# A change to a kernel

A Trainium2 kernel in raw Bass. Each change is traced through the code before it is run; then its result is given, and at the end why.

## The inputs

From the reference program:

~~~python
kernel_name = 'mk_flamingo_gated_d2_seqx_r4_040c79'
~~~

The reference program's inputs, by name, type and shape:

~~~text
x: float32 [2, 1024, 256]
ctx_768: float32 [2, 154, 192]
g_xattn: float32 [2]
g_ffn: float32 [2]
L0_xattn_Wq: float32 [256, 1024]
L0_xattn_Wk: float32 [192, 1024]
L0_xattn_Wv: float32 [192, 1024]
L0_xattn_Wo: float32 [1024, 256]
L0_xattn_bo: float32 [256]
L0_ffn_W1: float32 [8, 256, 1024]
L0_ffn_b1: float32 [8, 1024]
L0_ffn_W2: float32 [8, 512, 256]
L0_ffn_b2: float32 [8, 256]
L0_ffn_Wr: float32 [256, 8]
L0_ffn_br: float32 [8]
L1_xattn_Wq: float32 [256, 1024]
L1_xattn_Wk: float32 [192, 1024]
L1_xattn_Wv: float32 [192, 1024]
L1_xattn_Wout: float32 [1024, 256]
L1_xattn_bout: float32 [256]
L1_ffn_cn_w1: float32 [256, 256]
L1_ffn_cn_b1: float32 [256]
L1_ffn_cn_w2: float32 [256, 128]
L1_ffn_cn_b2: float32 [128]
L1_ffn_cn_w3: float32 [128, 64]
L1_ffn_cn_b3: float32 [64]
L1_ffn_cn_w4: float32 [64, 1]
L1_ffn_cn_b4: float32 [1]
L1_ffn_gc_w1: float32 [256, 128]
L1_ffn_gc_b1: float32 [128]
L1_ffn_gc_w2: float32 [128, 64]
L1_ffn_gc_b2: float32 [64]
L1_ffn_gc_w3: float32 [64, 1]
L1_ffn_gc_b3: float32 [1]
L1_ffn_adaptive_range: float32 [1]
~~~

## The kernel

This version passes the check below. Parts that the changes do not touch are left out, as marked.

~~~python
from contextlib import ExitStack
import numpy as np
import concourse.bass as bass
from concourse import mybir
F32 = mybir.dt.float32
F32R = mybir.dt.float32r
U32 = mybir.dt.uint32
ALU = mybir.AluOpType
ACT = mybir.ActivationFunctionType
AX = mybir.AxisListType
P = 128
EPS = 1e-5
class Attention:
    def __init__(self, index, heads_per_step, keys, remainder_width, scale, bodies):
        self.index = index
# ... lines 16 to 26 left out
def flamingo(nc, t_in, out):
    B, S, D = t_in["x"].shape
    T = B * S
    NT = T // P
    DK = D // P
    _, NKEY, DC = t_in["ctx_768"].shape
    CK = DC // 2
    KEYS = B * NKEY
    INNER = t_in["L0_xattn_Wq"].shape[1]
    NC = INNER // P
    E, _, H2 = t_in["L0_ffn_W1"].shape
    H = H2 // 2
# ... lines 39 to 45 left out
    STEPS = 4 * NT
    TOP = 2
    SLOTS = (TOP * T + E * (P - 1)) // P
    assert SLOTS % 2 == 1
    with ExitStack() as ctx:
        def sb(name, shape, dt=F32):
            return ctx.enter_context(nc.sbuf_tensor(name, shape, dt))
        sems = {}
        def sem(name):
            if name not in sems:
                sems[name] = ctx.enter_context(nc.semaphore(name))
            return sems[name]
        banks = ctx.enter_context(nc.psum_tensor("banks", [P, 8, 512], F32))
        x = sb("x", [P, NT, D])
        ident = sb("ident", [P, P])
        gates = sb("gates", [P, 4])
        stats = sb("stats", [P, NT, 6])
        mean_var = sb("mean_var", [P, NT, 2])
        moments = sb("moments", [P, 4, 2])
        loop_stats = sb("loop_stats", [P, 4, 6])
        zero_eps = sb("zero_eps", [P, 2])
        table = sb("table", [P, 3])
        minus_half = sb("minus_half", [P, NT])
        rstd = sb("rstd", [P, NT])
        xn = sb("xn", [P, D])
        x_biased = sb("x_biased", [P, 2, D])
        xT = sb("xT", [P, 2, DK, P])
# ... lines 73 to 81 stand in the diff
            with ExitStack() as place:
                if offset:
                    place.enter_context(nc.sbuf_tensor("before_" + "_".join(shapes), [P, offset], F32))
# ... lines 85 to 90 stand in the diff
            def __init__(self, name, size):
                self.buffer, self.at = sb(name, [P, size]), 0
            def part(self, n, pattern="p n -> p n", rows=P, dt=F32, **dims):
                view = self.buffer[0:rows, self.at:self.at + n]
                self.at += n
                if dt != F32:
                    view = view.bitcast(dt)
                return view.rearrange(pattern, **dims) if dims else view
        A_SIZE = 2 * NC * 308 + 2 * NC * 3 * P + 6 * 640 + 4 * NC * P
        Wo_high, = split_parts(NC * KW, Wo_high=[P, NC, D])
        K_high, = split_parts(2 * NC * 308 + NC * 3 * P, K_high=[P, NC, KW])
        oT0_high, = split_parts(A_SIZE - 2 * NC * P, oT0_high=[P, 2, NC, P])
        q_high, q_low = split_parts(A_SIZE - 4 * NC * P, q_high=[P, 2, NC, P], q_low=[P, 2, NC, P])
        reg_a = Region("region_a", A_SIZE)
        K0 = reg_a.part(2 * NC * 308, "p (b c n) -> p b c n", b=2, c=NC)
        V = reg_a.part(2 * NC * 3 * P, "p (b c i n) -> p b c i n", b=2, c=NC, i=3)
        probs = reg_a.part(2 * 640, "p (r n) -> p r n", r=2)
        normed = reg_a.part(2 * 640, "p (r n) -> p r n", r=2)
        probsT = reg_a.part(2 * 640, "p (r n) -> p r n", r=2)
        q = reg_a.part(2 * NC * P, "p (r c n) -> p r c n", r=2, c=NC)
        oT = reg_a.part(2 * NC * P, "p (r c n) -> p r c n", r=2, c=NC)
        ctx_rem = oT.rearrange("p r c n -> p (r c n)")[0:CK, 0:4 * P].rearrange("p (k b n) -> p k b n", k=2, b=2)
        ctx_rows = probsT.rearrange("p r n -> p (r n)")[:, 0:3 * DC].rearrange("p (r d) -> p r d", r=3)
        K1 = K0.rearrange("p b c n -> p (b c n)")[:, 0:NC * KW].rearrange("p (c n) -> p c n", c=NC)
        reg_a.at = 0
        b1 = reg_a.part(E * H2, "p (e n) -> p e n", e=E)
        W2 = reg_a.part(E * HK * D, "p (e k n) -> p e k n", e=E, k=HK)
        b2 = reg_a.part(E * D, "p (e n) -> p e n", e=E)
        reg_a.at = 0
        h1T = reg_a.part(NB * 2 * BLK, "p (j m n) -> p j m n", j=NB, m=2)
        h2T = reg_a.part(NB * BLK, "p (j n) -> p j n", j=NB)
        h3T = reg_a.part(NB * BLK, "p (j n) -> p j n", j=NB)
# ... lines 123 to 128 stand in the diff
        reg_b = Region("region_b", 8704)
        Wk = reg_b.part(2 * INNER, "p (k n) -> p k n", rows=CK, k=2)
        Wv = reg_b.part(2 * INNER, "p (k n) -> p k n", rows=CK, k=2)
        Wq = reg_b.part(DK * INNER, "p (k n) -> p k n", k=DK)
        Wo = reg_b.part(NC * D, "p (c n) -> p c n", c=NC)
        reg_b.at = 0
        xn_all = reg_b.part(NT * D, "p (t d) -> p t d", t=NT)
        xg = reg_b.part(2 * D, "p (r d) -> p r d", r=2)
        xgT = reg_b.part(2 * D, "p (r k n) -> p r k n", r=2, k=DK)
        y_slot = reg_b.part(2 * D, "p (r d) -> p r d", r=2)
        a_act = reg_b.part(2 * H, "p (r n) -> p r n", r=2)
        g_act = reg_b.part(2 * H, "p (r n) -> p r n", r=2)
        xeT = reg_b.buffer[:, reg_b.at - 4 * H:reg_b.at - 4 * H + 4 * D].rearrange("p (r k n) -> p r k n", r=4, k=DK)
        actT = reg_b.part(2 * H, "p (r k n) -> p r k n", r=2, k=HK)
        F16 = mybir.dt.float16
        reg_b.at = NT * D
        in_row = reg_b.part(TOP * NT * P // 2, "p (q m) -> p q m", dt=F16, q=TOP * NT)
        numbered = reg_b.part(TOP * NT * SLOTS // 2, "p (q j) -> p q j", dt=F16, q=TOP * NT)
        in_tile = reg_b.part(TOP * NT * SLOTS, "p (q j) -> p q j", q=TOP * NT)
        reg_b.at = 6 * INNER + NC * D
        iota_s = reg_b.part(SLOTS)
        slot_start = reg_b.part(SLOTS)
        iota_row = reg_b.part(P)
        token_id = reg_b.part(NT)
        iota_row16 = reg_b.part(P // 2, dt=F16)
        at = [0]
        def late(n, pattern="p n -> p n", rows=P, **dims):
            view = w1_region[0:rows, at[0]:at[0] + n]
# ... lines 157 to 163 stand in the diff
        cb1, cb2, cb3, cb4 = late(2), late(1), late(1, rows=64), late(1)
        gw1 = late(DK * 128, "p (k n) -> p k n", k=DK)
        gw2, gw3 = late(64), late(1, rows=64)
        gb1, gb2, gb3 = late(1), late(1, rows=64), late(1)
        reach = late(1)
        gw3_wide = late(P, rows=64)
        mean_sb = late(4, "p (k b) -> p k b", k=DK)
        g1, g2, g3 = late(2), late(2, rows=64), late(2)
        half_b4, half_gb3 = late(1), late(1)
        slope = late(2)
        level = late(4, "p (q b) -> p q b", q=2)
        level_part = late(2)
        block_sum = late(DK * NB, "p (k j) -> p k j", k=DK)
        mean_sum = late(4, "p (k b) -> p k b", k=DK)
# ... lines 178 to 184 stand in the diff
        top = sb("top", [P, NT, 8])
        top_at = sb("top_at", [P, NT, 8], U32)
        top_atf = sb("top_atf", [P, NT, TOP])
        chosen = sb("chosen", [P, TOP, NT, E])
        either = sb("either", [P, NT, E])
        totals = sb("totals", [P, NT, E])
        upto = sb("upto", [P, NT, E])
        place = sb("place", [P, NT, E])
        place_i = sb("place_i", [P, NT, E])
        slot_f = sb("slot_f", [P, TOP, NT])
        slot = sb("slot", [P, TOP, NT], U32)
        slot_now = sb("slot_now", [P, 2, TOP], U32)
        weight = sb("weight", [P, 4, NT])
        tiles_cmp = sb("tiles_cmp", [P, E, NT])
        tiles_of = sb("tiles_of", [P, E])
        tiles_end = sb("tiles_end", [P, E])
        tiles_base = sb("tiles_base", [P, E])
        iota_e = sb("iota_e", [P, E])
        iota_t = sb("iota_t", [P, NT])
# ... lines 204 to 210 left out
        xn_rows = nc.dram_tensor("xn_rows", [T, D], F32, kind="Internal").ap()
        y_slots = nc.dram_tensor("y_slots", [SLOTS * P, D], F32, kind="Internal").ap()
# ... lines 213 to 219 left out
        kmean = sb("kmean", [P, NC])
        scores = banks[:, 0:4, :].rearrange("p (r u) n -> p r u n", r=2)
        probsT_ps = banks[:, 4:6, :].rearrange("p u n -> p (u n)")
        o_ps = banks[:, 6, :]
        misc_ps = banks[:, 7, :]
# ... lines 225 to 238 left out
        def kv_units(L):
            units = [("k", c, 0) for c in range(NC)]
# ... lines 241 to 248 left out
        def kv_bank(n):
            return banks[:, n % 4] if n < NC else banks[:, 4 + (n - NC) % 3]
        def pe_kv(pe, L, kinds):
            base = KV0 * L.index
            pe.wait_ge(sem("wk_in"), 16 * (L.index + 1))
            for n, (kind, a, half) in enumerate(kv_units(L)):
                if kind not in kinds:
                    continue
                if n == NC:
                    pe.wait_ge(sem("wv_in"), 16 * (L.index + 1))
                    pe.wait_ge(sem("rem_ready"), 2)
                if n >= (4 if n < NC else NC + 3):
                    pe.wait_ge(sem("kv_sb"), base + n - (3 if n < NC else 2))
# ... lines 262 to 273 left out
        def dve_kv(dve, L, kinds, halves=range(NC)):
            base = KV0 * L.index
            for n, (kind, a, half) in enumerate(kv_units(L)):
# ... lines 277 to 280 left out
                if kind == "k" and L.index == 0:
                    for i in range(2):
                        rows = slice(64 * i, 64 * i + 64)
                        last = dve.tensor_scalar_mul(K0[rows, :, a, i * NKEY:(i + 1) * NKEY],
                                                     bank[rows, 0:KEYS].rearrange("p (b n) -> p b n", b=2), L.scale)
                elif kind == "k":
                    last = dve.tensor_scalar(K1[:, a, 0:KEYS], bank[:, 0:KEYS], L.scale, 0.0, ALU.mult, ALU.add,
                                             accum_out=kmean[:, a:a + 1])
# ... lines 289 to 296 left out
                else:
                    for j in range(L.hs):
                        rows = slice(L.rw * j, L.rw * (j + 1))
# ... lines 300 to 313 left out
        def pe_split(pe, o, left, right, start, stop):
            pe.matmul(o, left[0], right[0], start=start, stop=False)
            pe.matmul(o, left[0], right[1], start=False, stop=False)
            return pe.matmul(o, left[1], right[0], start=False, stop=stop)
        def pe_scores(pe, L, s, g, r, b):
            for u in range(2):
# ... lines 320 to 322 left out
                else:
                    mm = pe_split(pe, o, (q_high[:, r, c, :], q_low[:, r, c, :]), (K_high[:, c, :], K_low[:, c, :]),
                                  True, True)
            mm.then_inc(sem("s_ps"), 1)
        def pe_transpose_x(pe, src):
            for k in range(DK):
                mm = pe.transpose(misc_ps[:, k * P:(k + 1) * P], src[:, k * P:(k + 1) * P], ident[:])
            mm.then_inc(sem("xt_ps"), 1)
        def pe_q(pe, r, half):
            for c in range(4):
                for k in range(DK):
                    mm = pe.matmul(misc_ps[:, c * P:(c + 1) * P], Wq[:, k, (4 * half + c) * P:(4 * half + c + 1) * P],
                                   xT[:, r, k, :], start=(k == 0), stop=(k == DK - 1))
# ... lines 336 to 347 left out
        def pe_out(pe, L, r):
            for c in range(NC):
                mm = pe_split(pe, misc_ps[:, 0:D], [part[:, r, c, :] for part in oT_parts[L.index]],
                              [part[:, c, :] for part in Wo_parts[L.index]], c == 0, c == NC - 1)
            mm.then_inc(sem("y_ps"), 1)
        def pe_attention(pe, L):
            t0, s0 = NT * L.index, STEPS * L.index
# ... lines 355 to 362 left out
            pe.wait_ge(sem("kv_sb"), KV0 * L.index + NC)
# ... lines 364 to 418 left out
            pe.wait_ge(sem("p_norm"), s0 + STEPS)
            pe.wait_ge(sem("pt_sb_act"), s0 + STEPS - 1)
            pe.wait_ge(sem("pt_sb_dve"), s0 + STEPS - 1)
            pe_probsT(pe, L, 3)
            for s in (STEPS - 2, STEPS - 1):
                if L.index == 1:
                    pe_stage(pe, *EARLY[s - (STEPS - 2)], 0)
# ... lines 426 to 429 left out
            pe.wait_ge(sem("o_sb"), s0 + STEPS)
# ... lines 431 to 442 left out
        def pool_rstd(pool, t, n, which, count, slot=None):
            at = slice(t, t + n) if isinstance(t, int) else bass.ds(t, n)
            source = mean_var[:, at] if slot is None else moments[:, slot:slot + 1]
            pool.wait_ge(sem(f"var_{which}"), count)
            pool.tensor_tensor(mean_var[:, at], source, zero_eps[:, :].unsqueeze(1).broadcast_to([P, n, 2]), ALU.add)\
                .then_inc(sem(f"shift_{which}"), 1)
            pool.wait_ge(sem(f"shift_{which}"), count)
            pool.tensor_tensor(rstd[:, at], mean_var[:, at, 1], minus_half[:, 0:n], ALU.pow)\
# ... lines 451 to 458 left out
        def dve_normalize(dve, t):
            dve.tensor_scalar(xn[:], tile_of(x, t), column_of(mean_var[:, :, 0], t), column_of(rstd, t),
                              ALU.subtract, ALU.mult).then_inc(sem("xn_ready"), 1)
        def mix(dve, t, r, c):
# ... lines 463 to 467 left out
            dve.scalar_tensor_tensor(tile_of(x, t), y_pair[:, r, c, :], column_of(w, t), tile_of(x, t),
                                     ALU.mult, ALU.add).then_inc(sem("mixed" if c else "mixed_first"), 1)
        def dve_attention(dve, L):
            t0, s0 = NT * L.index, STEPS * L.index
# ... lines 472 to 481 left out
            def q_rest(t, r, half):
                dve.wait_ge(sem("q_high"), 2 * t + half + 1)
                part = slice(4 * half, 4 * half + 4)
                dve.tensor_tensor(q_low[:, r, part, :], misc_ps.rearrange("p (c n) -> p c n", c=4),
                                  q_high[:, r, part, :].bitcast(F32), ALU.subtract).then_inc(sem("q_sb"), 1)
# ... lines 487 to 495 left out
            if L.index == 1:
                dve.wait_ge(sem("kv_sb"), KV0 + NC)
# ... lines 498 to 502 left out
                dve.tensor_tensor(K_low[:], K1[:], K_high[:].bitcast(F32), ALU.subtract).then_inc(sem("K_split"), 1)
# ... lines 504 to 518 left out
            def row_max(g, s):
                dve.wait_ge(sem("s_ps"), s0 + s + 1)
                if L.index == 0:
                    dve.tensor_reduce(negmax[:, g % 2, :].rearrange("p (u i) -> p u i", u=2),
                                      scores[:, g % 2, :, 0:KEYS].rearrange("p u (i n) -> p u i n", i=2),
                                      AX.X, ALU.max, negate=True).then_inc(sem("bias_ready"), 1)
                    return
                m = scores[:, g % 2, :, KEYS]
                dve.tensor_reduce(negmax[:, g % 2, 0:2], scores[:, g % 2, :, 0:KEYS], AX.X, ALU.max,
                                  negate=True).then_inc(sem("negmax_done"), 1)
                dve.wait_ge(sem("negmax_done"), s + 1)
                dve.tensor_tensor(shifted[:, g % 2, 0:2], negmax[:, g % 2, 0:2], m,
                                  ALU.subtract).then_inc(sem("shifted_done"), 1)
                dve.wait_ge(sem("shifted_done"), s + 1)
                dve.tensor_tensor(bias1[:, g % 2, 0:2], shifted[:, g % 2, 0:2], m, ALU.add).then_inc(sem("bias_ready"), 1)
# ... lines 534 to 540 left out
            def evacuate_o(s, g, r):
                high, low = oT_parts[L.index]
                dve.wait_ge(sem("o_high"), s0 + s + 1)
                part = slice(2 * g, 2 * g + 2)
                dve.tensor_tensor(low[:, r, part, :], o_ps[:, 0:2 * P].rearrange("p (u n) -> p u n", u=2),
                                  high[:, r, part, :].bitcast(F32), ALU.subtract).then_inc(sem("o_sb"), 1)
            def add_y(t, r):
                dve.wait_ge(sem("y_ps"), t0 + t + 1)
                dve.wait_ge(sem("xb_ready"), t0 + t + 1)
                dve.scalar_tensor_tensor(tile_of(x, t), misc_ps[:, 0:D], gates[:, L.index:L.index + 1],
                                         x_biased[:, r, :], ALU.mult, ALU.add).then_inc(sem("y_done"), 1)
            def emit(i, first, last, before, batch, after):
                for r in range(2):
                    t = 2 * i + r
                    t_first, t_last = first and r == 0, last and r == 1
                    for g in range(4):
# ... lines 557 to 572 left out
                        if not (t_first and g < 3):
                            evacuate_o(s - 3, (g - 3) % 4, r if g == 3 else 1 - r)
# ... lines 575 to 583 left out
                            dve.wait_ge(sem("xt_ps"), t0 + t + 2)
                            if L.index == 1:
                                dve.wait_ge(sem("rstd_in"), max(4, t + 3) if isinstance(t, int) else t + 3)
                            dve_normalize(dve, t + 2)
                        if g == 1 and mixing:
                            mix(dve, t + 4, r, 1)
                        if g == 2 and not first:
                            aggregate(dve, t - 2, "out", None, slot=r)
                        if g == 2 and mixing:
                            stats_of(dve, t + 4, "in", slot=2 + r)
                        if g == 3 and not t_first:
                            add_y(t - 1, 1 - r)
                        if L.index == 1 and isinstance(t, int) and t >= NT - 5 and g < 3:
                            early = 3 * (t - (NT - 5)) + g
                            if early <= t - 3:
                                dve.wait_ge(sem("rstd_out"), OUT + early + 1)
                                first_cur(dve, early)
                        if g == 3 and mixing:
                            aggregate(dve, t + 4, "in", None, slot=2 + r)
# ... lines 603 to 610 stand in the diff
                stats_of(dve, t, "out")
            for t in (NT - 2, NT - 1):
                aggregate(dve, t, "out", t0 + t + 1, t == NT - 1)
        def act_attention(act, L):
            t0, s0 = NT * L.index, STEPS * L.index
            def evacuate_xT(t, r):
                act.wait_ge(sem("xt_ps"), t0 + t + 1)
                act.copy(xT[:, r], misc_ps[:, 0:D].rearrange("p (k n) -> p k n", k=DK)).then_inc(sem("xt_sb"), 1)
            def evacuate_probsT(s, parity):
                act.wait_ge(sem("pt_ps"), s0 + s + 1)
                act.copy(probsT[:, parity, 512:640], probsT_ps[:, 512:640]).then_inc(sem("pt_sb_act"), 1)
            def evacuate_q(t, r, half):
                act.wait_ge(sem("q_ps"), 2 * (t0 + t) + half + 1)
                into = q if L.index == 0 else q_high
                act.copy(into[:, r, 4 * half:4 * half + 4, :],
                         misc_ps.rearrange("p (c n) -> p c n", c=4)).then_inc(sem("q_sb" if L.index == 0 else "q_high"), 1)
            def evacuate_o(s, g, r):
                act.wait_ge(sem("o_ps"), s0 + s + 1)
                act.copy(oT_parts[L.index][0][:, r, 2 * g:2 * g + 2, :],
                         o_ps[:, 0:2 * P].rearrange("p (u n) -> p u n", u=2)).then_inc(sem("o_high"), 1)
            def exponentials(g, s):
# ... lines 632 to 634 left out
                for j in range(L.hs):
                    u, i = (j // 2, j % 2) if L.index == 0 else (j, 0)
                    e = act.activation(pr[:, j, 0:L.keys], scores[:, g % 2, u, i * L.keys:(i + 1) * L.keys], ACT.Exp,
                                       bias=bias[:, g % 2, j:j + 1], accum_out=sums[:, g % 2, j:j + 1])
                e.then_inc(sem("p_exp"), 1)
            if L.index == 1:
                act.wait_ge(sem("kmean_done"), 1)
                act.copy(K_high[:], K1[:]).then_inc(sem("K_high"), 1)
                act.wait_ge(sem("wo_in"), 32)
                act.copy(Wo_high[:], Wo[:]).then_inc(sem("Wo_high"), 1)
# ... lines 645 to 649 left out
            if L.index == 0:
                act.wait_ge(sem("kv_ps"), NC)
                act.wait_ge(sem("wo_in"), 16)
                act.copy(Wo0_high[:], Wo[:]).then_inc(sem("Wo_high"), 1)
            def emit(i, first, last, before, batch, after):
                for r in range(2):
                    t = 2 * i + r
                    t_first, t_last = first and r == 0, last and r == 1
                    for g in range(4):
# ... lines 659 to 672 left out
                        if not (t_first and g < 2):
                            evacuate_o(s - 2, (g - 2) % 4, r if g >= 2 else 1 - r)
# ... lines 675 to 677 left out
            evacuate_probsT(STEPS - 1, 1)
            for n in range(2):
                if L.index == 1:
                    act_stage(act, *EARLY[n], 0)
                evacuate_o(STEPS - 2 + n, 2 + n, 1)
# ... lines 683 to 695 left out
        def pool_attention(pool, L):
            t0, s0 = NT * L.index, STEPS * L.index
            def emit(i, first, last, before, batch, after):
                for r in range(2):
                    t = 2 * i + r
                    for g in range(4):
# ... lines 702 to 716 left out
                        if L.index == 0 and first and r == 0 and g < 2:
                            pool.wait_ge(sem("Wo_high"), 1)
                            pool.wait_ge(sem("kv_ps"), KV0)
                            part = slice(g * NC // 2, (g + 1) * NC // 2)
                            pool.tensor_tensor(Wo0_low[:, part], Wo[:, part], Wo0_high[:, part].bitcast(F32),
                                               ALU.subtract).then_inc(sem("Wo_split"), 1)
# ... lines 723 to 730 left out
                        if g == 2:
                            pool.wait_ge(sem("xn_ready"), t0 + t + 1)
                            if not first:
                                pool.wait_ge(sem("y_done"), t0 + t - 1)
                            pool.tensor_tensor(x_biased[:, r, :], tile_of(x, t), gated_bo[:],
                                               ALU.add).then_inc(sem("xb_ready"), 1)
            if L.index == 0:
                pool.wait_ge(sem("eps_ready"), 1)
                pool_rstd(pool, 0, 4, "in", 1)
                pool.wait_ge(sem("gates_ready"), 1)
                pool.wait_ge(sem("bo_in"), 16)
                pool.tensor_tensor(gated_bo[:], gated_bo[:], gates[:, 0:1].broadcast_to([P, D]), ALU.mult)\
                    .then_inc(sem("gbo_ready"), 1)
                pool_rstd(pool, 4, NT - 4, "in", 2)
                pool.wait_ge(sem("gbo_ready"), 1)
            else:
                pool.wait_ge(sem("bo_in"), 32)
                pool.tensor_tensor(gated_bo[:], gated_bo[:], gates[:, 1:2].broadcast_to([P, D]), ALU.mult)\
                    .then_inc(sem("gbo_ready"), 1)
                pool_rstd(pool, 2, 2, "in", 4)
                pool.wait_ge(sem("Wo_high"), 2)
# ... lines 752 to 757 stand in the diff
            pe.wait_ge(sem("y_done"), NT)
            for n in range(NT + 3):
                if n < NT:
                    pe.wait_ge(sem("xe_ready"), n + 1)
                    if n >= 4:
                        pe.wait_ge(sem("xet_sb"), n - 3)
                    for k in range(DK):
                        mm = pe.transpose(banks[:, n % 4, k * P:(k + 1) * P], xn_all[:, n, k * P:(k + 1) * P], ident[:])
                    mm.then_inc(sem("xet_ps"), 1)
                if n >= 3:
                    t = n - 3
                    pe.wait_ge(sem("xet_sb"), t + 1)
                    for k in range(DK):
                        mm = pe.matmul(banks[:, 4 + t // 4, t * E:(t + 1) * E], xeT[:, t % 4, k, :], Wr[:, k, :],
                                       start=(k == 0), stop=(k == DK - 1), skip_group_check=True)
                    mm.then_inc(sem("logit_ps"), 1)
            pe.wait_ge(sem("either_ready"), NT // 4)
            pe.matmul(banks[:, 4, 0:NT * E], before[:], either.rearrange("p t e -> p (t e)"), start=True, stop=True)
            pe.matmul(banks[:, 5, 0:NT * E], ones[:], either.rearrange("p t e -> p (t e)"), start=True, stop=True)\
                .then_inc(sem("rank_ps"), 1)
            for n in range(TOP * NT):
# ... lines 779 to 781 left out
                mm = pe.matmul(banks[:, 6, 0:SLOTS], in_row[:, n, :], numbered[:, n, :], start=(n == 0),
                               stop=(n == TOP * NT - 1))
            mm.then_inc(sem("token_ps"), 1)
        def pool_routing(pool):
            pool.wait_ge(sem("in_tile_ready"), 1)
            for c in range(TOP):
                n = slice(c * NT, (c + 1) * NT)
                pool.tensor_tensor(numbered[:, n], in_tile[:, n], token_id.unsqueeze(2).broadcast_to([P, NT, SLOTS]),
                                   ALU.mult).then_inc(sem("numbered_ready"), 1)
        def dve_routing(dve):
# ... lines 792 to 798 left out
            for t in range(NT):
                dve.tensor_scalar(xn_all[:, t, :], x[:, t, :], mean_var[:, t, 0:1], rstd[:, t:t + 1],
                                  ALU.subtract, ALU.mult).then_inc(sem("xe_ready"), 1)
            for t0 in range(0, NT, 4):
                at = slice(t0, t0 + 4)
                dve.wait_ge(sem("logit_ps"), t0 + 4)
                link(dve.tensor_tensor(logits[:, at], banks[:, 4 + t0 // 4, t0 * E:(t0 + 4) * E].rearrange("p (t e) -> p t e", t=4),
                                       br[:, :].unsqueeze(1).broadcast_to([P, 4, E]), ALU.add))
# ... lines 807 to 812 left out
                link(dve.tensor_copy(top_atf[:, at], top_at[:, at, 0:TOP]))
                for c in range(TOP):
                    last = dve.tensor_tensor(chosen[:, c, at], iota_e[:].unsqueeze(1).broadcast_to([P, 4, E]),
                                             top_atf[:, at, c].unsqueeze(2).broadcast_to([P, 4, E]), ALU.is_equal)
                link(last)
                dve.tensor_tensor(either[:, at], chosen[:, 0, at], chosen[:, 1, at], ALU.add)\
                    .then_inc(sem("either_ready"), 1)
            dve.tensor_tensor(weight[:, 0, :], top[:, :, 1], top[:, :, 0], ALU.subtract).then_inc(sem("margin_ready"), 1)
            dve.wait_ge(sem("rank_ps"), 1)
            link(dve.tensor_copy(totals[:], banks[:, 5, 0:NT * E].rearrange("p (t e) -> p t e", t=NT)))
            for e in range(E):
                last = dve.tensor_tensor_scan(upto[:, :, e], ones[:, 0:NT], totals[:, :, e], 0.0, ALU.mult, ALU.add)
# ... lines 825 to 827 left out
            link(dve.tensor_reduce(tiles_of[:], tiles_cmp[:], AX.X, ALU.add))
            link(dve.tensor_tensor_scan(tiles_end[:], ones[:, 0:E], tiles_of[:], 0.0, ALU.mult, ALU.add))
            link(dve.tensor_tensor(owner_cmp, iota_s[0:1, :].unsqueeze(2).broadcast_to([1, SLOTS, E]),
                                   tiles_end[0:1, :].unsqueeze(1).broadcast_to([1, SLOTS, E]), ALU.is_ge))
            link(dve.tensor_reduce(owner_f[:], owner_cmp, AX.X, ALU.add))
            dve.tensor_scalar(owner[:], owner_f[:], float(E - 1), None, ALU.min).then_inc(sem("owner_ready"), 1)
            link(dve.tensor_tensor(tiles_base[:], tiles_end[:], tiles_of[:], ALU.subtract))
            link(dve.tensor_tensor(place_i[:], upto[:], totals[:], ALU.subtract))
            link(dve.tensor_tensor(place[:], place_i[:], banks[:, 4, 0:NT * E].rearrange("p (t e) -> p t e", t=NT), ALU.add))
            link(dve.scalar_tensor_tensor(place_i[:], tiles_base[:].unsqueeze(1).broadcast_to([P, NT, E]), float(P),
                                          place[:], ALU.mult, ALU.add))
            for c in range(TOP):
                link(dve.tensor_tensor(place[:], chosen[:, c], place_i[:], ALU.mult))
                link(dve.tensor_reduce(slot_f[:, c, :], place[:], AX.X, ALU.add))
# ... lines 842 to 845 left out
            link(dve.tensor_tensor(slot_part[:, 1], slot_f[:], slot_part[:, 0], ALU.subtract))
# ... lines 847 to 855 left out
            dve.tensor_copy(token_of[:], banks[:, 6, 0:SLOTS]).then_inc(sem("token_ready"), 1)
# ... lines 857 to 861 left out
        def act_routing(act):
            for t in range(NT):
# ... lines 864 to 866 left out
                act.copy(xeT[:, t % 4], banks[:, t % 4, 0:D].rearrange("p (k n) -> p k n", k=DK)).then_inc(sem("xet_sb"), 1)
# ... lines 868 to 894 left out
        def pe_experts(pe):
# ... lines 896 to 898 left out
            def turn_x(j, i, r):
                pe.wait_ge(sem(f"xg_in{r}"), 16 * (i + 1))
                for k in range(DK):
                    mm = pe.transpose(misc_ps[:, k * P:(k + 1) * P], xg[:, r, k * P:(k + 1) * P], ident[:])
                mm.then_inc(sem("xgt_ps"), 1)
            def hidden(e, r, part):
                for k in range(DK):
                    w = W1[:, bass.ds(e, 1), k, part * H:(part + 1) * H].rearrange("p a n -> p (a n)")
                    mm = pe.matmul(banks[:, 2 * r + part, :], xgT[:, r, k, :], w, start=(k == 0), stop=(k == DK - 1))
# ... lines 908 to 915 left out
            def emit(i):
                first = isinstance(i, int) and i == 0
                for j, r in body_tiles(i):
# ... lines 919 to 928 left out
                    for k in range(HK):
                        mm = pe.transpose(banks[:, 4 + r, k * P:(k + 1) * P], a_act[:, r, k * P:(k + 1) * P], ident[:])
# ... lines 931 to 941 left out
                    for k in range(HK):
                        w = W2[:, bass.ds(e, 1), k, :].rearrange("p a n -> p (a n)")
                        mm = pe.matmul(o_ps[:, 0:D], actT[:, r, k, :], w, start=(k == 0), stop=(k == HK - 1))
                    mm.then_inc(sem("ey_ps"), 1)
            slot_bodies(pe, emit)
        def act_experts(act):
            def evacuate_x(j, r):
                act.wait_ge(sem("xgt_ps"), j + 1)
                act.copy(xgT[:, r], misc_ps[:, 0:D].rearrange("p (k n) -> p k n", k=DK)).then_inc(sem("xgt_sb"), 1)
# ... lines 951 to 956 left out
            def emit(i):
                first = isinstance(i, int) and i == 0
                for j, r in body_tiles(i):
# ... lines 960 to 962 left out
                    act.copy(actT[:, r], banks[:, 4 + r, :].rearrange("p (k n) -> p k n", k=HK)).then_inc(sem("at_sb"), 1)
# ... lines 964 to 969 left out
        def dve_experts(dve):
            dve.wait_ge(sem("owner_ready"), 1)
            dve.wait_ge(sem("b12_in"), 32)
            def inputs(j, r, wait_free):
                e = owner_of(dve, j)
                for part, buf, ps, read in ((0, a_act, "ha_ps", "a_read"), (1, g_act, "hg_ps", "g_read")):
# ... lines 976 to 981 left out
                    dve.tensor_tensor(buf[:, r, :], banks[:, 2 * r + part, :],
                                      b1[:, bass.ds(e, 1), part * H:(part + 1) * H].rearrange("p a n -> p (a n)"),
                                      ALU.add).then_inc(sem(read), 1)
            inputs(0, 0, False)
            def emit(i):
                first = isinstance(i, int) and i == 0
                for j, r in body_tiles(i):
# ... lines 989 to 994 left out
                    dve.tensor_tensor(y_slot[:, r], o_ps[:, 0:D], b2[:, bass.ds(e, 1), :].rearrange("p a n -> p (a n)"),
                                      ALU.add).then_inc(sem("ey_sb"), 1)
# ... lines 997 to 1028 left out
        def load_coupling(eng):
            n = "L1_ffn_"
            def ld(dst, src):
                eng.dma_start(dst, src).then_inc(sem("coupling_in"), 16)
            ld(cw1, t_in[n + "cn_w1"].rearrange("(k p) n -> p k n", p=P))
# ... lines 1034 to 1045 left out
        LOADS = 16
# ... lines 1047 to 1052 left out
        def cycles(eng, emit):
            emit(0)
            with eng.Fori(1, CYCLES - 1) as c:
                emit(c)
            emit(CYCLES - 1)
        def is_first(c):
            return isinstance(c, int) and c == 0
        def is_last(c):
            return isinstance(c, int) and c == CYCLES - 1
        def pe_stage(pe, kind, j, c):
            if kind == "turn":
                if is_first(c):
                    pe.wait_ge(sem("cur_first"), 4 * j + 4)
                else:
                    pe.wait_ge(sem("cur_ready"), NB * (c - 1) + j + 1)
                for k in range(DK):
                    for t in range(4):
                        mm = pe.transpose(banks[:, 2 * j + k, t * P:(t + 1) * P],
                                          cur[:, 4 * j + t, k * P:(k + 1) * P], ident[:])
                mm.then_inc(sem("turn_ps"), 1)
            elif kind == "l1":
# ... lines 1074 to 1081 stand in the diff
                for k in range(2):
                    mm = pe.matmul(banks[:, 2 * j, :], cw2[:, k, :], h1T[:, j, k, :], start=(k == 0), stop=(k == 1))
                mm.then_inc(sem("l2_ps"), 1)
            elif kind == "l3":
                pe.wait_ge(sem("l2_sb"), NB * c + j + 1)
                pe.matmul(banks[0:64, 2 * j + 1, :], cw3, h2T[:, j, :], start=True, stop=True).then_inc(sem("l3_ps"), 1)
            else:
                pe.wait_ge(sem("l3_sb"), NB * c + j + 1)
                for t in range(4):
                    mm = pe.matmul(banks[:, 2 * j, t:t + 1], h3T[0:64, j, t * P:(t + 1) * P], cw4, start=True, stop=True)
                mm.then_inc(sem("l4_ps"), 1)
        def pe_coupling(pe):
            def global_layer(n):
                o = banks[:, 2 * NB - 1, 2 * n:2 * n + 2]
                if n == 0:
                    pe.wait_ge(sem("mean_sb"), 1)
                    for k in range(DK):
                        mm = pe.matmul(o, gw1[:, k, :], mean_sb[:, k, :], start=(k == 0), stop=(k == DK - 1))
                elif n == 1:
                    pe.wait_ge(sem("g_sb"), 1)
                    mm = pe.matmul(o[0:64], gw2, g1, start=True, stop=True)
                else:
                    pe.wait_ge(sem("g_sb"), 2)
                    pe.wait_ge(sem("gw3_wide_ready"), 1)
# ... lines 1106 to 1111 stand in the diff
                        global_layer(AFTER.index((kind, j)))
                    if is_first(c) and (kind, j) == ("l1", NB - 1):
                        pe.wait_ge(sem("g_sb"), 3)
                    pe_stage(pe, kind, j, c)
            cycles(pe, emit)
        AFTER = [("l1", 2), ("l2", 1), ("l3", 0)]
# ... lines 1118 to 1130 stand in the diff
                    a = act.activation(h1T[:, j, m, :], banks[:, 2 * j + m, :], ACT.Gelu, bias=cb1[:, m:m + 1])
                a.then_inc(sem("l1_sb"), 1)
            elif kind == "l2":
                act.wait_ge(sem("l2_ps"), NB * c + j + 1)
                act.activation(h2T[:, j, :], banks[:, 2 * j, :], ACT.Gelu, bias=cb2).then_inc(sem("l2_sb"), 1)
            elif kind == "l3":
                act.wait_ge(sem("l3_ps"), NB * c + j + 1)
                act.activation(h3T[0:64, j, :], banks[0:64, 2 * j + 1, :], ACT.Gelu, bias=cb3).then_inc(sem("l3_sb"), 1)
            else:
                act.wait_ge(sem("l4_ps"), NB * c + j + 1)
                act.activation(tf[:, 4 * j:4 * j + 4], banks[:, 2 * j, 0:4], ACT.Tanh, bias=half_b4,
                               scale=0.5).then_inc(sem("tf_ready"), 1)
        def act_coupling(act):
            act.wait_ge(sem("coupling_in"), 16 * LOADS)
            act.wait_ge(sem("halves_ready"), 1)
            def global_layer(n):
                dst, rows, bias = ((g1, P, gb1), (g2, 64, gb2), (g3, P, half_gb3))[n]
                src = banks[0:rows, 2 * NB - 1, 2 * n:2 * n + 2]
                act.wait_ge(sem("g_ps"), n + 1)
                if n < 2:
                    act.activation(dst, src, ACT.Gelu, bias=bias).then_inc(sem("g_sb"), 1)
                else:
                    act.activation(dst, src, ACT.Tanh, bias=bias, scale=0.5).then_inc(sem("g_sb"), 1)
            def emit(c):
                for kind, j in (FIRST_ORDER if is_first(c) else ORDER):
                    if is_first(c) and (kind, j) in AFTER:
                        global_layer(AFTER.index((kind, j)))
                    act_stage(act, kind, j, c)
            cycles(act, emit)
# ... lines 1160 to 1175 stand in the diff
            dve.wait_ge(sem("level_step"), 1)
            dve.tensor_scalar_mul(mean_sb, mean_sum, 1.0 / S).then_inc(sem("mean_sb"), 1)
            dve.wait_ge(sem("g_sb"), 3)
            dve.tensor_scalar(level_part, g3, reach, 0.7, ALU.mult, ALU.mult).then_inc(sem("level_step"), 1)
            dve.wait_ge(sem("level_step"), 2)
            dve.tensor_scalar(level[:, 0, :], level_part, 1.0, 0.1, ALU.mult, ALU.add)
            dve.tensor_scalar(level[:, 1, :], level_part, -1.0, -0.1, ALU.mult, ALU.add).then_inc(sem("level_step"), 1)
            dve.wait_ge(sem("level_step"), 3)
            def coefficients(j, c):
                b = j // (NB // B)
                tiles = slice(4 * j, 4 * j + 4)
                dve.wait_ge(sem("tf_ready"), NB * c + j + 1)
                t2 = tf[:, tiles].unsqueeze(2).broadcast_to([P, 4, 2])
                dve.tensor_scalar(coef[:, tiles, 0:4:3], t2, slope[:, 0:1], level[:, 0, b:b + 1], ALU.mult, ALU.add)
                dve.tensor_scalar(coef[:, tiles, 1:3], t2, slope[:, 1:2], level[:, 1, b:b + 1], ALU.mult, ALU.add)\
                    .then_inc(sem("coef_ready"), 1)
            def twisted(j):
                return twist[:, 4 * j:4 * j + 4, :]
            def update(j, c):
                tiles = slice(4 * j, 4 * j + 4)
                dve.wait_ge(sem("twist_ready"), NB * c + j + 1)
                dve.tensor_tensor(cur[:, tiles, :], cur[:, tiles, :], twisted(j), ALU.add)\
                    .then_inc(sem("cur_ready"), 1)
            def gain(j, source, name):
                tiles = slice(4 * j, 4 * j + 4)
                dve.scalar_tensor_tensor(x[:, tiles, :], source, gates[:, 3:4], x[:, tiles, :],
                                         ALU.mult, ALU.add).then_inc(sem(name), 1)
            def last_twist(j):
                dve.wait_ge(sem("coef_ready"), NB * (CYCLES - 1) + j + 1)
                twist_half(dve, j, 1).then_inc(sem("half_twisted"), 1)
                dve.wait_ge(sem("half_twisted"), j + 1)
                dve.wait_ge(sem("twist_ready"), NB * (CYCLES - 1) + j + 1)
                dve.wait_ge(sem("x_partial"), j + 1)
# ... lines 1209 to 1214 stand in the diff
                    for j in range(NB):
# ... lines 1216 to 1228 stand in the diff
            src = slice(128, 256) if h == 0 else slice(0, 128)
            return eng.tensor_tensor(
                twist[:, tiles, h * 128:(h + 1) * 128].rearrange("p t (s n) -> p t s n", s=2),
                cur[:, tiles, src].rearrange("p t (s n) -> p t s n", s=2),
                coef[:, tiles, 2 * h:2 * h + 2].unsqueeze(3).broadcast_to([P, 4, 2, 64]), ALU.mult)
        def pool_coupling(pool):
            def emit(c):
                for j in range(NB):
                    pool.wait_ge(sem("coef_ready"), NB * c + j + 1)
                    half = twist_half(pool, j, 0)
                    if not is_last(c):
                        half = twist_half(pool, j, 1)
                    half.then_inc(sem("twist_ready"), 1)
            cycles(pool, emit)
        @block.sync
        def _(sp):
            xs = t_in["x"].rearrange("b s d -> (b s) d").rearrange("(t p) d -> p t d", p=P)
            c2 = t_in["ctx_768"].rearrange("b s d -> (b s) d")
# ... lines 1247 to 1271 left out
            for j in range(NB):
                sp.wait_ge(sem("x_final"), j + 1)
                sp.dma_start(outs[:, 4 * j:4 * j + 4], x[:, 4 * j:4 * j + 4]).then_inc(sem("stored"), 16)
            sp.wait_ge(sem("stored"), 16 * NB)
# ... lines 1276 to 1327 left out
        def _(dve):
            dve.wait_ge(sem("ctxT_ps"), 1)
            dve.tensor_copy(ctxT[:, :, :], banks[0:CK, 0:2, 0:KEYS]).then_inc(sem("ctxT_ready"), 1)
# ... lines 1331 to 1348 left out
        def _(pe):
            pe.wait_ge(sem("ctx_in"), 32)
            pe.wait_ge(sem("ident_ready"), 1)
            for k in range(2):
                for r in range(3):
                    n = P if r < 2 else KEYS - 256
                    mm = pe.transpose(banks[0:CK, k, r * P:r * P + n], ctx_rows[0:n, r, k * CK:(k + 1) * CK],
# ... lines 1356 to 1382 left out
~~~

## The check

Each version is built for the chip and then run in the instruction-level simulator with its race detector on. The run must end, and the outputs must be finite and agree with the reference within bounds. A version can fail by a data race, a semaphore race, a deadlock, NaN or inf, wrong values, a read of memory that it has not written, or a refusal by the build. The simulator fills memory that was never written with NaN and refuses most reads of bytes that still belong to an earlier tile. The race detector takes semaphore waits and drains, with what follows from them, as order. Queue order serves between TensorE's matmuls and transposes, except in the row-tile case below; on another engine it does not order a compute instruction's write after an earlier compute instruction's read, whatever the distance. It also counts as data races, when nothing orders them, two engines on one PSUM bank and 32-partition quadrant, reads included; two matmuls from different row tiles of one tiling mode into one bank and quadrant; and two Pool instructions in which different Q7 cores both read or both write the same 16 partitions, the cores being counted from each operand's start partition. A wait on an engine's compute instruction covers its earlier compute instructions. Most reads of SBUF or PSUM bytes last written under another tensor's name are refused, padding included.

## Change 1, to the kernel above

~~~diff
--- before.py
+++ after.py
@@ -73,9 +73,6 @@
         gated_bo = sb("gated_bo", [P, D])
         ctxT = sb("ctxT", [CK, 2, KEYS])
         ctx_rem1 = sb("ctx_rem1", [CK, 2, P])
-        BLK = 4 * P
-        NB = T // BLK
-        CYCLES = 3
         ones = sb("ones", [P, P])
         before = sb("before", [P, P])
         def split_parts(offset, **shapes):
@@ -85,6 +82,12 @@
                 return [place.enter_context(nc.sbuf_tensor(n, shape, F32R)) for n, shape in shapes.items()]
         KW = KEYS + 2
         K_low, Wo_low = split_parts(E * DK * H2 - NC * (KW + D), K_low=[P, NC, KW], Wo_low=[P, NC, D])
+        BLK = 4 * P
+        NB = T // BLK
+        CYCLES = 3
+        curT_high, = split_parts(NT * D, curT_high=[P, NB, DK, BLK])
+        cw1_high, cw1_low = split_parts(E * DK * H2 - NC * (KW + D) - 2 * DK * 256, cw1_high=[P, DK, 256],
+                                        cw1_low=[P, DK, 256])
         w1_region = sb("W1", [P, E * DK * H2])
         W1 = w1_region[:].rearrange("p (e k n) -> p e k n", e=E, k=DK)
         class Region:
@@ -123,6 +126,7 @@
         twist = reg_a.part(4 * D * NB, "p (t d) -> p t d", d=D)
         Wo0_high, Wo0_low = split_parts(0, Wo0_high=[P, NC, D], Wo0_low=[P, NC, D])
         oT_high, oT_low = split_parts(0, oT_high=[P, 2, NC, P], oT_low=[P, 2, NC, P])
+        curT_low, = split_parts(NC * 2 * 2 * P, curT_low=[P, NB, DK, BLK])
         oT0_low, = split_parts(6 * INNER, oT0_low=[P, 2, NC, P])
         oT_parts = ((oT0_high, oT0_low), (oT_high, oT_low))
         Wo_parts = ((Wo0_high, Wo0_low), (Wo_high, Wo_low))
@@ -157,7 +161,7 @@
             at[0] += n
             return view.rearrange(pattern, **dims) if dims else view
         cur = late(NT * D, "p (t d) -> p t d", t=NT)
-        curT = late(NB * DK * BLK, "p (j k n) -> p j k n", j=NB, k=DK)
+        late(NB * DK * BLK)
         cw1 = late(DK * 256, "p (k n) -> p k n", k=DK)
         cw2 = late(2 * 128, "p (k n) -> p k n", k=2)
         cw3, cw4 = late(64), late(1, rows=64)
@@ -178,7 +182,7 @@
         tf = late(NT)
         y_pair = late(4 * D, "p (r i d) -> p r i d", r=2, i=2)
         coef = late(NT * 4, "p (t q) -> p t q", t=NT)
-        assert at[0] <= E * DK * H2 - NC * (KW + D)
+        assert at[0] <= E * DK * H2 - NC * (KW + D) - 2 * DK * 256
         Wr = sb("Wr", [P, DK, E])
         br = sb("br", [P, E])
         logits = sb("logits", [P, NT, E])
@@ -603,8 +607,10 @@
             bodies(dve, L, emit)
             evacuate_o(STEPS - 3, 1, 1)
             evacuate_probsT(STEPS - 1, 1)
-            evacuate_o(STEPS - 2, 2, 1)
-            evacuate_o(STEPS - 1, 3, 1)
+            for n in range(2):
+                if L.index == 1:
+                    turned_rest(dve, n, 0)
+                evacuate_o(STEPS - 2 + n, 2 + n, 1)
             add_y(NT - 1, 1)
             for t in (NT - 2, NT - 1):
                 dve.wait_ge(sem("y_done"), t0 + t + 1)
@@ -752,6 +758,11 @@
                 pool.tensor_tensor(Wo_low[:], Wo[:], Wo_high[:].bitcast(F32), ALU.subtract).then_inc(sem("Wo_split"), 1)
                 pool.wait_ge(sem("gbo_ready"), 2)
             bodies(pool, L, emit)
+            if L.index == 1:
+                pool.wait_ge(sem("coupling_in"), 16 * LOADS)
+                pool.tensor_copy(cw1_high[:], cw1).then_inc(sem("cw1_high"), 1)
+                pool.wait_ge(sem("cw1_high"), 1)
+                pool.tensor_tensor(cw1_low[:], cw1, cw1_high[:].bitcast(F32), ALU.subtract).then_inc(sem("cw1_split"), 1)
             pool_rstd(pool, NT - 2, 2, "out", OUT * (L.index + 1))
         def pe_routing(pe):
             pe.wait_ge(sem("wr_in"), 32)
@@ -1074,8 +1085,9 @@
                 pe.wait_ge(sem("turn_sb"), NB * c + j + 1)
                 for m in range(2):
                     for k in range(DK):
-                        mm = pe.matmul(banks[:, 2 * j + m, :], cw1[:, k, m * P:(m + 1) * P], curT[:, j, k, :],
-                                       start=(k == 0), stop=(k == DK - 1))
+                        cols = slice(m * P, (m + 1) * P)
+                        mm = pe_split(pe, banks[:, 2 * j + m, :], (cw1_high[:, k, cols], cw1_low[:, k, cols]),
+                                      (curT_high[:, j, k, :], curT_low[:, j, k, :]), k == 0, k == DK - 1)
                 mm.then_inc(sem("l1_ps"), 1)
             elif kind == "l2":
                 pe.wait_ge(sem("l1_sb"), NB * c + j + 1)
@@ -1106,6 +1118,7 @@
                     mm = pe.matmul(o, gw3_wide, g2, start=True, stop=True)
                 mm.then_inc(sem("g_ps"), 1)
             pe.wait_ge(sem("coupling_in"), 16 * LOADS)
+            pe.wait_ge(sem("cw1_split"), 1)
             def emit(c):
                 for kind, j in (FIRST_ORDER if is_first(c) else ORDER):
                     if is_first(c) and (kind, j) in AFTER:
@@ -1118,13 +1131,7 @@
         def act_stage(act, kind, j, c):
             if kind == "turn":
                 act.wait_ge(sem("turn_ps"), NB * c + j + 1)
-                if is_first(c):
-                    for k in range(DK):
-                        a = act.activation(curT[:, j, k, :], banks[:, 2 * j + k, :], ACT.Copy,
-                                           accum_out=block_sum[:, k, j:j + 1])
-                else:
-                    a = act.copy(curT[:, j], banks[:, 2 * j:2 * j + 2, :])
-                a.then_inc(sem("turn_sb"), 1)
+                act.copy(curT_high[:, j], banks[:, 2 * j:2 * j + 2, :]).then_inc(sem("turn_high"), 1)
             elif kind == "l1":
                 act.wait_ge(sem("l1_ps"), NB * c + j + 1)
                 for m in range(2):
@@ -1160,16 +1167,26 @@
         def first_cur(dve, t):
             dve.tensor_scalar(tile_of(cur, t), tile_of(x, t), column_of(mean_var[:, :, 0], t), column_of(rstd, t),
                               ALU.subtract, ALU.mult).then_inc(sem("cur_first"), 1)
+        def turned_rest(dve, j, c):
+            turned = banks[:, 2 * j:2 * j + 2, :]
+            if is_first(c):
+                dve.wait_ge(sem("turn_ps"), j + 1)
+                dve.tensor_reduce(block_sum[:, :, j], turned, AX.X, ALU.add)
+            dve.wait_ge(sem("turn_high"), NB * c + j + 1)
+            dve.tensor_tensor(curT_low[:, j], turned, curT_high[:, j].bitcast(F32), ALU.subtract)\
+                .then_inc(sem("turn_sb"), 1)
         def dve_coupling(dve):
             dve.wait_ge(sem("rstd_out"), 2 * OUT)
             for t in (NT - 3, NT - 2, NT - 1):
                 first_cur(dve, t)
+            turned_rest(dve, 2, 0)
             dve.wait_ge(sem("coupling_in"), 16 * LOADS)
             dve.tensor_scalar_mul(half_b4, cb4, 0.5)
             dve.tensor_scalar_mul(half_gb3, gb3, 0.5).then_inc(sem("halves_ready"), 1)
             dve.tensor_scalar_mul(slope[:, 0:1], reach, 0.3)
             dve.tensor_scalar_mul(slope[:, 1:2], reach, -0.3)
             dve.tensor_copy(gw3_wide, gw3.broadcast_to([64, P])).then_inc(sem("gw3_wide_ready"), 1)
+            turned_rest(dve, 3, 0)
             dve.wait_ge(sem("turn_sb"), NB)
             sums_of = block_sum.rearrange("p k (b j) -> p k b j", b=B)
             dve.tensor_reduce(mean_sum, sums_of, AX.X, ALU.add).then_inc(sem("level_step"), 1)
@@ -1209,6 +1226,8 @@
                 gain(j, twisted(j), "x_final")
             def emit(c):
                 if is_last(c):
+                    turned_rest(dve, 2, c)
+                    turned_rest(dve, 3, c)
                     for j in range(NB):
                         dve.wait_ge(sem("cur_ready"), NB * (c - 1) + j + 1)
                         gain(j, cur[:, 4 * j:4 * j + 4, :], "x_partial")
@@ -1216,13 +1235,19 @@
                         coefficients(j, c)
                         last_twist(j)
                     return
+                if not is_first(c):
+                    turned_rest(dve, 2, c)
+                    turned_rest(dve, 3, c)
                 coefficients(0, c)
                 coefficients(1, c)
                 update(0, c)
                 coefficients(2, c)
                 coefficients(3, c)
-                for j in range(1, NB):
-                    update(j, c)
+                update(1, c)
+                turned_rest(dve, 0, c + 1)
+                update(2, c)
+                turned_rest(dve, 1, c + 1)
+                update(3, c)
             cycles(dve, emit)
         def twist_half(eng, j, h):
             tiles = slice(4 * j, 4 * j + 4)
~~~

### Trace

1. The diff, hunk by hunk.
- BLK, NB and CYCLES move down. New aliases over W1: `curT_high` at NT*D, and `cw1_high`/`cw1_low` just below K_low.
- New alias `curT_low` over region_b at NC*2*2*P.
- `curT` becomes a bare reservation `late(NB * DK * BLK)`, and the late assert is tightened by 2*DK*256.
- The attention tail on DVE gains `turned_rest(dve, n, 0)` for L1, n = 0, 1.
- Pool gains the cw1 split after bodies, with semaphores cw1_high and cw1_split.
- PE "l1" goes through pe_split. pe_coupling waits for cw1_split.
- ACT "turn" becomes one copy that increments turn_high. Its accumulating Copy into block_sum is gone.
- DVE `turned_rest` does the block sums, writes curT_low and increments turn_sb. Calls are added in dve_coupling and in its emit.

2. Sizes. With D=256, DK=2, NC=8, H2=1024 and INNER=1024, take NB=4 (the loops and two-bank blocks fill eight banks), so NT=16. K0's width of 308 gives KEYS=308 and KW=310. E=8 gives SLOTS=39, which is odd. W1 is then 16384 words, and K_low starts at 16384-8*566=11856. cw1_high sits at 10832..11344 and cw1_low at 11344..11856. The late sum is: cur 4096, reserved 8192, cw1 8704, cw2 8960, small weights up to gw3_wide 9483, then mean_sb to mean_sum 9515, tf 9531, y_pair 10555, coef 10619. That is at most 10832, so the assert holds. `curT_high` is 4096 words at 4096..8192, exactly the reserved hole.

3. Does curT_low land on live data? Region_b has Wk 0..2048, Wv ..4096, Wq 4096..6144, Wo 6144..8192. oT_high and oT_low cover 0..4096, which are still live at the L1 tail. curT_low covers 4096..8192, clear of both. Blocks 0 and 1 overwrite Wq and blocks 2 and 3 overwrite Wo. The first write of block 0 follows `dve.wait_ge(sem("turn_high"), ...)`, which follows turn_ps, which PE raises on a transpose issued after all its L1 q matmuls. TensorE matmuls complete in order, so the Wq reads are finished. Wo was last read in the split at the start of L1, and PE's output matmuls depend on that split. The iota constants at 8192 and above are untouched.

4. Names. PE reads curT_high, written by ACT under that name, and curT_low, written by DVE under that name. Pool writes cw1_high from `cw1`, loaded by DMA as W1, after `coupling_in` reaches 16*LOADS. It waits on cw1_high before the subtraction, and PE waits for cw1_split before the coupling. Pool touches only SBUF there. DVE and ACT may read PSUM, and their outputs are SBUF.

5. Matmul flags: for k=0 pe_split gives start=True, then False, False. For k=1 it gives False three times, with the stop on the last. Each m has its own bank 2j+m, full 512 columns. The three-product sum accumulates correctly, dropping only low*low.

6. Turn stage, first cycle, j=0. PE transposes into banks 0 and 1 and raises turn_ps to 1. ACT:
`act.wait_ge(sem("turn_ps"), NB * c + j + 1)` is a wait for 1, then `act.copy(curT_high[:, j], banks[:, 2 * j:2 * j + 2, :])` reads banks 0 and 1 on all partitions.
DVE:
`dve.wait_ge(sem("turn_ps"), j + 1)` is also a wait for 1, then `dve.tensor_reduce(block_sum[:, :, j], turned, AX.X, ALU.add)` reads banks 0 and 1 on all partitions.
Is there an order between these two reads? `turn_high` is awaited only after the reduce is issued, so it orders the subtraction after the ACT copy but not the reduce. The ACT copy waits on nothing that the reduce increments; the reduce has no increment at all. Before the stage, DVE's previous work and ACT's previous work are joined only by older semaphores, which cannot cover the new instructions.

7. Could a read beside a read be harmless? The Trainium skill's PSUM page states that ScalarE and VectorE reading one bank and quadrant together raise PSUM_COLLISION, and that such reads mostly return wrong data. The check likewise counts reads. The bank, quadrants and engines all match here, so the pair is an unordered conflict.

8. The same for the other blocks. j=1: both wait for turn_ps 2, banks 2 and 3. j=2 in dve_coupling: both wait for 3, banks 4 and 5. j=3: both wait for 4, banks 6 and 7. Here DVE first runs the half_b4 and slope work, which only moves time; ACT may be late or early, and no semaphore separates them. All four blocks of cycle 0 are exposed.

9. Later cycles: is_first is false, so only the subtraction reads PSUM, after turn_high NB*c+j+1. For c=1, j=0 that is a wait for 5, raised by ACT's copy itself. Those reads are ordered. PE's write to the bank in l1 waits for turn_sb, whose increment on the subtraction also covers the earlier reduce.

10. Progress. At the L1 tail, PE runs EARLY stages before the last outputs, ACT does likewise, and DVE inserts turned_rest in the same place. cur_first for tiles 0..7 comes from the in-loop first_cur. In emit, `turned_rest(dve, 0, c + 1)` follows update(0,c) and update(1,c), and turn 0 of the next cycle needs only cur_ready NB*c+1. `turned_rest(dve, 1, c + 1)` needs NB*c+2, already given. Blocks 2 and 3 are finished at the head of the next emit, after update(3). ORDER itself is left out. Nothing printed shows a cycle. Counts close at NB per cycle for turn_high and turn_sb.

11. block_sum: all four reduces precede `dve.wait_ge(sem("turn_sb"), NB)`, and that wait covers earlier DVE instructions, so mean_sum sees complete sums.

12. Weighing: storage, naming, accumulation and progress hold on the printed lines. The first-cycle reduce in turned_rest shares banks 2j and 2j+1 with ACT's copy, both gated only by turn_ps. That is unordered on every schedule, and it is met first at j=0 in the L1 tail. The forecast is a data race by PSUM bank conflict.

Verdict before the run: it fails with a data race (chance of passing: 4 in 100).

### Result

The version failed with a data race.

~~~text
PsumBankConflict: PSUM bank conflict (core 0): Activation READ(banks) and the earlier DVE READ(banks) both use PSUM bank 0, partitions 0-31, and nothing orders them: the earlier instruction is DVE instruction #1245 and engine Activation is only synchronized with DVE instructions through #1241.
Prior Instruction I-4959 : DVE TensorReduce wait:S[turn_ps]>=1 out=[dt.float32@W1_set+9503:[[16384, 128], [4, 2]]] in=[dt.float32@banks_set:[[4096, 128], [512, 2], [1, 512]]] op=AluOpType.add axis=AxisListType.X 
Current Instruction I-2491 : ACT TensorCopy wait:S[turn_ps]>=1 out=[dt.float32r@curT_high_set:[[4096, 128], [1, 1024]]] in=[dt.float32@banks_set:[[4096, 128], [1, 1024]]]  update:S[turn_high]++1
~~~

## Trying a fix

Step 6 found it: DVE's TensorReduce into W1_set+9503 (I-4959, DVE #1245) and ACT's copy into curT_high (I-2491) both wait only for turn_ps>=1 and read bank 0; Activation's order reaches #1241. The reduce needs the turn_high wait first, which also mends blocks 1 to 3.

~~~diff
--- before.py
+++ after.py
@@ -1170,8 +1170,7 @@
         def turned_rest(dve, j, c):
             turned = banks[:, 2 * j:2 * j + 2, :]
+            dve.wait_ge(sem("turn_high"), NB * c + j + 1)
             if is_first(c):
-                dve.wait_ge(sem("turn_ps"), j + 1)
                 dve.tensor_reduce(block_sum[:, :, j], turned, AX.X, ALU.add)
-            dve.wait_ge(sem("turn_high"), NB * c + j + 1)
             dve.tensor_tensor(curT_low[:, j], turned, curT_high[:, j].bitcast(F32), ALU.subtract)\
                 .then_inc(sem("turn_sb"), 1)
~~~

ACT raises turn_high only when its copy is complete, so both DVE reads of banks 2j and 2j+1 now follow it, and the PE l1 write still waits for turn_sb, which covers both. No count or space changes, and the turn_high wait already stood in turned_rest, ahead of the subtraction that increments turn_sb, so no new cycle arises. The remaining risk is a hidden fault in the left-out stage orders, in the placement of the coupling loads, or in the aliases; it looks small. Chance of passing: 87 in 100.

The patched version deadlocked.

~~~text
DeadlockException: Deadlock detected!
simulate(): machine quiescent with 60 timeline(s) still parked — deadlock:
  core 0 I-1229: parked on SemWait { wait: SyncWait { sync_type: semaphore, id: 163, ant_name: Some("coef_ready"), wait_mode: sem_ge_imm, wait_value: Some(1), wait_reg: None }, receive_overhead_ns: 35 }
  core 0 I-1230: parked on DeviceAcquire { device: Engine { engine: Pool, component: WAIT_STAGE }, role: OTHER, parts: DeviceParts { mask: 65535, mode: 0 } }
  core 0 I-1232: parked on DeviceAcquire { device: Engine { engine: Pool, component: WAIT_STAGE }, role: OTHER, parts: DeviceParts { mask: 65535, mode: 0 } }
  core 0 I-1233: parked on DeviceAcquire { device: Engine { engine: Pool, component: WAIT_STAGE }, role: OTHER, parts: DeviceParts { mask: 65535, mode: 0 } }
[cut]
~~~

### A second try, on top of the first

The bank conflict no longer shows; a second fault that it hid does. The cut message prints Pool's queue only: I-1229 waits for coef_ready>=1, DVE's first coefficients, and the other listed entries queue on Pool's WAIT_STAGE. DVE never arrives. The change put turned_rest(dve, 2, 0) at the head of dve_coupling, where it waits for turn_high>=3. EARLY likely holds only turns 0 and 1, so turn 2's copy comes from act_coupling's emit, behind its wait for halves_ready>=1. DVE raises halves_ready only after turned_rest(2, 0), so each engine waits for the other; step 10 missed that circle. The repair can raise halves_ready before DVE waits for turn 2. Moving the call below that line does so, while turned_rest(3, 0) already stands below it. Dropping ACT's wait would leave half_b4 and half_gb3 unordered.

~~~diff
--- before.py
+++ after.py
@@ -1179,8 +1179,8 @@
             for t in (NT - 3, NT - 2, NT - 1):
                 first_cur(dve, t)
-            turned_rest(dve, 2, 0)
             dve.wait_ge(sem("coupling_in"), 16 * LOADS)
             dve.tensor_scalar_mul(half_b4, cb4, 0.5)
             dve.tensor_scalar_mul(half_gb3, gb3, 0.5).then_inc(sem("halves_ready"), 1)
+            turned_rest(dve, 2, 0)
             dve.tensor_scalar_mul(slope[:, 0:1], reach, 0.3)
             dve.tensor_scalar_mul(slope[:, 1:2], reach, -0.3)
~~~

DVE now raises halves_ready after waiting only for coupling_in, so ACT can enter its stages and copy turn 2, and DVE then finishes blocks 2 and 3 in order. The turn_sb counts stay 3 and 4, and all block sums still precede the wait for NB. Later cycles ask for turns in the order 0 to 3, which suits any likely ORDER. The left-out stage lists and a further race behind the deadlock remain the risk. Chance of passing: 85 in 100.

The patched version passed the check.

The pass confirms that the two hunks together suffice. The first hunk alone deadlocked, the second alone was not run, and the patched version was not run on a chip. The patch cures both faults.

Try 1's "also mends blocks 1 to 3" is likely too wide: `halves_ready` likely already ordered block 2.

Try 2 guessed at EARLY. "after waiting only for coupling_in" omits `rstd_out`. "would leave half_b4 and half_gb3 unordered" is false for `half_gb3`, which stays ordered through `mean_sb` and `g_ps`; `half_b4` likely does too, since ACT's l4 stages likely come after its third global layer in the left-out FIRST_ORDER.

## Why change 1 failed

The deciding rule, that two engines may not use one PSUM bank and quadrant at once, reads included, comes from the check and from the Trainium skill's PSUM page. By that page a chip raises `PSUM_COLLISION` and colliding reads mostly return wrong data, so a run is harmed whenever the two overlap (not run on a chip). Before the change ACT was the only reader of these banks in the turn stage: its accumulating Copy made the block sums as it copied, so no second reader needed an order.

The second fault follows another rule: an engine issues in program order, so a wait placed ahead of an increment delays it, and the engine awaited must not need that increment first. Before the change only `rstd_out`, `cur_first` work and `coupling_in` stood ahead of `halves_ready` in `dve_coupling`, and none of these asks for ACT's turn 2. The fault came with the change; the first run stopped before it could show.

The trace in hindsight. The forecast of the first run was right, and step 6 decided it; step 7 added the reads-included rule. The offset in the message, 9503, agrees with step 2's layout.

Step 10 is false in "Nothing printed shows a cycle", and step 12 is false where it says that progress holds on the printed lines. The deadlock of the first try bears that out, and moving `turned_rest(dve, 2, 0)` below the `halves_ready` increment removed it; only the contents of EARLY and FIRST_ORDER were left to inference. The first try's forecast looked for a new cycle from its own patch, not for one already in the change.

Step 8 is likely false for j=2 in "no semaphore separates them" and in "All four blocks of cycle 0 are exposed": with that ACT copy in `act_coupling`, `halves_ready` covers the earlier reduce. The order that spared block 2 the race is the one that closed the deadlock. Steps 3 and 10 leaned partly on left-out orders; the patched version's pass supports what they concluded about storage and the later cycles.

To carry over. When a second engine gains a read of a PSUM bank, check that the two reads touch different quadrants or that some chain of waits puts one after the other's completion, since a shared producer semaphore leaves them unordered. When a new wait is inserted ahead of an existing increment, check that the engine awaited does not need that increment, directly or through another engine, before it can give what the new wait asks for.
